# A change to a kernel

A Trainium2 kernel in raw Bass. Each change is traced through the code before it is run; then its result is given, and at the end why.

## The inputs

From the reference program:

~~~python
kernel_name = 'mk_perceiver_d1_seqx_r2_b3fb58'
~~~

The reference program's inputs, by name, type and shape:

~~~text
x: float32 [16, 64, 512]
ctx_1024: float32 [16, 512, 512]
L0_xattn_Wq1: float32 [512, 512]
L0_xattn_Wk1: float32 [512, 512]
L0_xattn_Wv1: float32 [512, 512]
L0_xattn_Wq2: float32 [512, 512]
L0_xattn_Wk2: float32 [512, 512]
L0_xattn_Wv2: float32 [512, 512]
L0_xattn_fc1_w: float32 [512, 512]
L0_xattn_fc1_b: float32 [512]
L0_xattn_fc2_w: float32 [512, 512]
L0_xattn_fc2_b: float32 [512]
L0_xattn_ln1_g: float32 [512]
L0_xattn_ln1_b: float32 [512]
L0_xattn_ln2_g: float32 [512]
L0_xattn_ln2_b: float32 [512]
L0_xattn_ln3_g: float32 [512]
L0_xattn_ln3_b: float32 [512]
L0_attn_W_in: float32 [512, 2048]
L0_attn_conv_w: float32 [1024, 4]
L0_attn_conv_b: float32 [1024]
L0_attn_W_xproj: float32 [1024, 48]
L0_attn_W_dt: float32 [16, 1024]
L0_attn_b_dt: float32 [1024]
L0_attn_A_log: float32 [16]
L0_attn_D_skip: float32 [16]
L0_attn_W_out: float32 [1024, 512]
L0_attn_ln_g: float32 [1024]
L0_attn_ln_b: float32 [1024]
L0_ffn_gate_w: float32 [512, 16]
L0_ffn_gate_b: float32 [16]
L0_ffn_ew1: float32 [16, 512, 1024]
L0_ffn_ew3: float32 [16, 512, 1024]
L0_ffn_ew2: float32 [16, 1024, 512]
L0_ffn_sw1: float32 [2, 512, 1024]
L0_ffn_sw3: float32 [2, 512, 1024]
L0_ffn_sw2: float32 [2, 1024, 512]
~~~

## The kernel

This version passes the check below. Parts that the changes do not touch are left out, as marked.

~~~python
import math
from collections import namedtuple
from contextlib import ExitStack
import concourse.bass as bass
from concourse import mybir
F32 = mybir.dt.float32
U32 = mybir.dt.uint32
ALU = mybir.AluOpType
ACT = mybir.ActivationFunctionType
AX = mybir.AxisListType
P = 128
D = 512
KD = D // P
NB = 16
L = 64
N = NB * L
NT = N // P
# ... lines 18 to 22 left out
C = 1024
MC = C // P
NS = 16
Q = 8
# ... lines 27 to 49 left out
def build_constants(nc, c, s_const):
    pool = nc.gpsimd
    n = [0]
    def put(ins, wait=False):
        ins.then_inc(s_const, 1)
# ... lines 55 to 76 left out
    put(pool.memset(c["causal"][L:P, 0:L], 1.0), wait=True)
# ... lines 78 to 87 left out
def attention(nc, d, c, sb, sem, ps, s_const, make_constants, xres, s_x, load_ahead, zero_rows, xfp):
# ... lines 89 to 101 left out
    fc1 = sb("fc1", [P, KD, D])
# ... lines 103 to 146 left out
    s_q_mm = sem("A_q_mm")
# ... lines 148 to 163 left out
    s_c = sem("A_c")
    s_z2 = sem("A_z2")
    s_x2 = sem("A_x2")
    s_tr2 = sem("A_tr2")
    s_uT = sem("A_uT")
    s_f1_mm = sem("A_f1_mm")
    s_h = sem("A_h")
    s_z3 = sem("A_z3")
    s_done = sem("A_done")
# ... lines 173 to 177 left out
    s_ownx = sem("A_ownx")
# ... lines 179 to 184 left out
    def sync(sp):
# ... lines 186 to 202 left out
        sp.dma_start(fc1[:], w_view(d["fc1_w"])).then_inc(s_w["rest"], 16)
# ... lines 204 to 218 left out
    def gpsimd(pool):
        n_const[0] = make_constants(pool, zeros)
        def rsqrt(n, t):
            pool.wait_ge(s_var[n], t + 1)
            nc.gpsimd.tensor_tensor(ve[n][:], mv[n][:, 1:2], c["eps"][:, 0:1], ALU.add).then_inc(s_ve[n], 1)
            pool.wait_ge(s_ve[n], t + 1)
            nc.gpsimd.tensor_tensor(rstd[n][:], ve[n][:], c["minus_half"][:, 0:1], ALU.pow).then_inc(s_rstd[n], 1)
        def prologue():
            rsqrt(0, 0)
            rsqrt(1, 0)
            rsqrt(0, 1)
        def biased(t):
            pool.wait_ge(s_x2, t + 1)
            if t > 0:
                pool.wait_ge(s_done, t)
            nc.gpsimd.tensor_tensor(x2b[:], x2[:], fc2_b[:], ALU.add).then_inc(s_x2b, 1)
        def prologue():
            rsqrt(0, 0)
# ... lines 237 to 249 stand in the diff
        return pieces(prologue=prologue, step=step, rsqrt=rsqrt, biased=biased)
    def tensor(pe):
# ... lines 252 to 328 left out
        def cross_values(t):
            pe.wait_ge(s_c, t + 1)
            for k in range(KD):
                mm = nc.tensor.matmul(ps[:, B_Z, :], cT[:, k, :], wv2[:, k, :], start=(k == 0), stop=(k == KD - 1))
            mm.then_inc(s_z2, 1)
        def x2_transposed(t):
            pe.wait_ge(s_x2, t + 1)
# ... lines 336 to 338 left out
        def hidden(t):
            pe.wait_ge(s_uT, t + 1)
            widths_out(B_F, fc1, uT, s_f1_mm)
        def feed_forward(t, ks):
            pe.wait_ge(s_h, 4 * t + 4)
            if t > 0:
                pe.wait_ge(s_ownx, 2 * t - 1)
            for k in ks:
                mm = nc.tensor.matmul(ps[:, B_Y, :], hT[:, k, :], fc2[:, k, :], start=(k == 0), stop=(k == KD - 1))
            if KD - 1 in ks:
                mm.then_inc(s_z3, 1)
# ... lines 350 to 401 left out
        return pieces(prologue=prologue, step=step, cross_energies=cross_energies, x2_transposed=x2_transposed,
                      keys_that_count=keys_that_count, contexts=contexts, contexts_transposed=contexts_transposed,
                      cross_probabilities_transposed=cross_probabilities_transposed, cross_values=cross_values,
                      hidden=hidden, feed_forward=feed_forward)
    def scalar(act):
# ... lines 407 to 413 left out
        def copy_of(s_ready, n, dst, bank, s_out):
            act.wait_ge(s_ready, n)
            nc.scalar.copy(flat(dst), ps[:, bank, :]).then_inc(s_out, 1)
# ... lines 417 to 426 left out
        def relu(t):
            act.wait_ge(s_f1_mm, t + 1)
            for m in range(KD):
                nc.scalar.activation(hT[:, m, :], ps[:, B_F, m * P:(m + 1) * P], ACT.Relu,
                                     bias=fc1_b[:, m:m + 1]).then_inc(s_h, 1)
# ... lines 432 to 443 left out
        def step(t, q, more):
            if t > 0:
                copy_of(s_tr2, t, uT, B_F, s_uT)
            if more:
                copy_of(s_tr, 2 * t + 3, tT, B_TR, s_tT)
            softmax(1, t)
            if more:
                copy_of(s_q_mm, 2 * t + 3, q1T, B_TR, s_q)
            copy_of(s_pT_mm[1], t + 1, pr2T, B_E2, s_pT[1])
            context_rows(t)
            if more:
                softmax(0, t + 1)
            if t > 0:
                relu(t - 1)
            copy_of(s_cT_mm, t + 1, cT, B_C, s_c)
            if more:
                probabilities(t + 1)
                copy_of(s_tr, 2 * t + 4, tT, B_TR, s_tT)
                copy_of(s_q_mm, 2 * t + 4, q2T[1 - q], B_TR, s_q)
# ... lines 463 to 468 left out
        return pieces(prologue=prologue, step=step, softmax=softmax, context_rows=context_rows, relu=relu,
                      x2_transposed=x2_transposed, contexts_transposed=contexts_transposed,
                      cross_probabilities_transposed=cross_probabilities_transposed)
    OWN_F, OWN_B, OWN_X = 5, 5, 2
    def vector(dve):
# ... lines 474 to 483 left out
        def affine(n, src, dst, t, s_own, count, s_out):
# ... lines 485 to 489 left out
            nc.vector.scalar_tensor_tensor(dst, dst, rstd[n][:], ln[:, 2 * n - 1, :], ALU.mult,
                                           ALU.add).then_inc(s_out, 1)
# ... lines 492 to 506 left out
        def mask(t):
# ... lines 508 to 511 left out
            dve.wait_ge(s_ownf, OWN_F * t + 1)
            nc.vector.scalar_tensor_tensor(msk1[:], msk1[:], BIG, ps[:, B_E, 0:P], ALU.mult,
                                           ALU.add).then_inc(s_ownf, 1)
            dve.wait_ge(s_ownf, OWN_F * t + 2)
            nc.vector.tensor_reduce(top[0][:], msk1[:], AX.X, ALU.max).then_inc(s_ownf, 1)
            dve.wait_ge(s_ownf, OWN_F * t + 3)
            nc.vector.tensor_scalar(nmx[0][:], top[0][:], -SCALE, None, ALU.mult).then_inc(s_bias[0], 1)
        def x1_sum(t, q):
            dve.wait_ge(s_exp[0], t + 1)
            nc.vector.reciprocal(rinv[0][:], rsum[0][:]).then_inc(s_ownf, 1)
            dve.wait_ge(s_ownf, OWN_F * t + 4)
            dve.wait_ge(s_z1, t + 1)
            nc.vector.scalar_tensor_tensor(x1[q][:], ps[:, B_V, :], rinv[0][:], xn[:], ALU.mult,
                                           ALU.add).then_inc(s_ownf, 1)
            dve.wait_ge(s_ownf, OWN_F * t + 5)
# ... lines 527 to 532 left out
        def cross_mask(t):
# ... lines 534 to 537 left out
            dve.wait_ge(s_ownb, OWN_B * t + 1)
            nc.vector.tensor_tensor(msk2[:], msk2[:], ps[:, B_E2, :], ALU.add).then_inc(s_ownb, 1)
            dve.wait_ge(s_ownb, OWN_B * t + 2)
            nc.vector.tensor_reduce(top[1][:], msk2[:], AX.X, ALU.max).then_inc(s_ownb, 1)
            dve.wait_ge(s_ownb, OWN_B * t + 3)
            nc.vector.tensor_scalar(nmx[1][:], top[1][:], -SCALE, None, ALU.mult).then_inc(s_bias[1], 1)
        def x2_sum(t, q):
            dve.wait_ge(s_exp[1], t + 1)
            nc.vector.reciprocal(rinv[1][:], rsum[1][:]).then_inc(s_ownb, 1)
            dve.wait_ge(s_ownb, OWN_B * t + 4)
            dve.wait_ge(s_z2, t + 1)
# ... lines 549 to 551 left out
            nc.vector.scalar_tensor_tensor(x2[:], ps[:, B_Z, :], rinv[1][:], x1[q][:], ALU.mult,
                                           ALU.add).then_inc(s_ownb, 1)
            dve.wait_ge(s_ownb, OWN_B * t + 5)
            statistics(2, x2[:])
            aggregate(2)
        def x3_sum(t):
            dve.wait_ge(s_x2b, t + 1)
            dve.wait_ge(s_z3, t + 1)
            nc.vector.tensor_tensor(x3[:], ps[:, B_Y, :], x2b[:], ALU.add).then_inc(s_ownx, 1)
            dve.wait_ge(s_ownx, OWN_X * t + 1)
            statistics(3, x3[:])
            aggregate(3)
        def result(t):
            affine(3, x3[:], x3[:], t, s_ownx, OWN_X * t + 2, s_y3)
            dve.wait_ge(s_y3, t + 1)
            nc.vector.tensor_tensor(xres[:, t, :], xres[:, t, :], x3[:], ALU.add).then_inc(s_done, 1)
            dve.wait_ge(s_done, t + 1)
        def prologue():
# ... lines 570 to 574 left out
            mask(0)
            x1_sum(0, 0)
            dve.wait_ge(s_w["ln"], 16 * 6)
# ... lines 578 to 584 stand in the diff
                count_keys(t + 1)
                mask(t + 1)
            if t >= 2:
                x3_sum(t - 2)
                result(t - 2)
            if more:
# ... lines 591 to 596 stand in the diff
                input_statistics(t + 2)
                input_norm(t + 2)
        def x2_normed(t, q):
            x2_sum(t, q)
            affine(2, x2[:], x2[:], t, s_gain2, t + 1, s_x2)
# ... lines 602 to 608 stand in the diff
    table = {}
    for t in range(2, NT):
        for place in places[t]:
            table[t, place] = len(table)
    assert len(table) == 2 * UN
    return table
def state_space(nc, d, c, sb, sem, ps, xres, w_in_a, s_w_in, xf_d, xfp, logits, s_xf_d, s_zero_d, load_ahead, a):
# ... lines 616 to 629 left out
    FIRST_PAIRS = 5
    unit = filler()
    NK = P // Q
# ... lines 633 to 640 left out
    chan = sb("chan", [P, MC, 9])
# ... lines 642 to 647 left out
    xe = sb("xe", [P, MC, 2, L + 3])
    zs = [sb(f"zs{q}", [P, MC, P]) for q in range(2)]
    xc = [sb(f"xc{q}", [P, MC, P]) for q in range(2)]
# ... lines 651 to 658 left out
    t0 = sb("t0", [P, MC, P])
    t1 = sb("t1", [P, MC, P])
    pos = sb("pos", [P, MC, P])
    dts = sb("dts", [P, MC, P])
    dec = sb("dec", [P, MC, P])
    v = [sb(f"v{a}", [P, MC, P]) for a in range(2)]
    tmp = sb("tmp", [P, MC, P])
    y = [sb(f"y{q}", [P, MC, P]) for q in range(2)]
    prod = [sb(f"prod{q}", [P, MC, P]) for q in range(2)]
    vend = sb("vend", [P, MC, P])
    b_rep = prod[1]
    vT = sb("vT", [P, C])
    st = sb("st", [P, MC, NK * NS])
# ... lines 672 to 700 left out
    s_xm = sem("B_xm")
    s_tr = sem("B_tr")
    s_xmT = sem("B_xmT")
# ... lines 704 to 710 stand in the diff
    s_bt_mm = sem("B_bt_mm")
    s_bt = sem("B_bt")
    s_dt_mm = sem("B_dt_mm")
# ... lines 714 to 717 left out
    s_cbw = sem("B_cbw")
# ... lines 719 to 747 left out
    s_out = sem("B_out")
# ... lines 749 to 753 left out
    s_front = sem("B_dve_front")
    s_chain = sem("B_dve_chain")
    s_back = sem("B_dve_back")
# ... lines 757 to 762 stand in the diff
        return ps[:, a:b, :].rearrange("p b n -> p (b n)")
    def sync(sp):
# ... lines 765 to 769 left out
        sp.wait_ge(a.s_q_mm, 2 * NT - 1)
        sp.dma_start(chan[:], d["chan"]).then_inc(s_chan, 16)
# ... lines 772 to 792 left out
        sp.wait_ge(a.s_done, NT)
# ... lines 794 to 803 left out
            sp.dma_start(xf_d[t * P:(t + 1) * P, :], xf[:]).then_inc(s_xf_d, 16)
            ring(t, 5)
# ... lines 806 to 811 stand in the diff
            pool.wait_ge(a.s_e[1], NT - 1)
            pool.memset(xe[:].rearrange("p m b t -> p (m b) t")[:, :, 0:3], 0.0).then_inc(s_zero, 1)
# ... lines 814 to 819 left out
            pool.memset(in_sequence[:].rearrange("p (a t) -> p a t", t=L)[:, :, 0:1], 0.0).then_inc(s_zero, 1)
        def rsqrt(n, t):
            pool.wait_ge(s_var[n], t + 1)
            nc.gpsimd.tensor_tensor(ve[n][:], mv[n][:, 1:2], c["eps"][:, 0:1], ALU.add).then_inc(s_ve[n], 1)
            pool.wait_ge(s_ve[n], t + 1)
            nc.gpsimd.tensor_tensor(rstd[n][:], ve[n][:], c["minus_half"][:, 0:1], ALU.pow).then_inc(s_rstd[n], 1)
        def pairs(t):
# ... lines 827 to 829 left out
        def b_by_chunk(t):
# ... lines 831 to 833 left out
        def chunk_products(t, q, distances):
# ... lines 835 to 837 left out
            for j in distances:
# ... lines 839 to 848 left out
                nc.gpsimd.tensor_tensor(
                    vend[:].rearrange("p m (k t) -> p (m k) t", t=Q)[:, :, Q - 1 - j:Q - j],
# ... lines 851 to 857 stand in the diff
        def step(t, q, more, more2):
            if t > 0:
                last_products(t, q)
            if more2:
                rsqrt(0, t + 2)
            if more:
                pairs(t + 1)
                pool.wait_ge(s_u_mm, 4 * t + 4)
                b_by_chunk(t + 1)
# ... lines 867 to 873 stand in the diff
            pe.wait_ge(s_brep, MC)
            for m in range(MC):
# ... lines 876 to 878 left out
        def input_transposed(t):
            pe.wait_ge(s_xm, t + 1)
            for k in range(KD):
                mm = nc.tensor.transpose(ps[:, B_TR, k * P:(k + 1) * P], xms[t][:, k * P:(k + 1) * P], c["ident"][:])
            mm.then_inc(s_tr, 1)
        def projection_in(t, j):
            banks = B_FIRST_XZ[t] if t < 2 else B_XZ
            if j == 0:
                pe.wait_ge(s_w_in, 16 * KD)
                pe.wait_ge(s_xmT, t + 1)
            for a in range(4):
                m = 4 * j + a
                for k in range(KD):
                    mm = nc.tensor.matmul(ps[:, banks[j], a * P:(a + 1) * P], w_in[k][:, m * P:(m + 1) * P],
                                          xmT[:, k, :], start=(k == 0), stop=(k == KD - 1))
            mm.then_inc(s_xz_mm, 1)
        def input_evicted(t, j):
            pe.wait_ge(s_xz, 4 * t + j + 1)
            if j < 2:
                pe.wait_ge(s_c0, MC * t + 4 * j + 4)
        def projection_x(t, q):
            pe.wait_ge(s_xc, t + 1)
            pe.wait_ge(s_w, N_W)
            if t == 0:
                pe.wait_ge(a.s_c, NT)
# ... lines 904 to 924 left out
        def pairs(t):
# ... lines 926 to 987 left out
        def output(t, q):
# ... lines 989 to 992 left out
            mm.then_inc(s_out, 1)
# ... lines 994 to 1066 left out
        return pieces(input_transposed=input_transposed, projection_in=projection_in, input_evicted=input_evicted,
                      projection_x=projection_x, time_steps=time_steps, pairs=pairs, offset_out=offset_out, step=step,
                      shared_down=shared_down)
    def scalar(act):
        def decay_rates():
            act.wait_ge(s_chan, 16)
            nc.scalar.activation(a_neg[:], chan[:, :, 5], ACT.Exp).then_inc(s_aexp, 1)
        def offset_in():
            act.wait_ge(a.s_z3, NT)
            for m in range(MC):
                nc.scalar.activation(b_rep[:, m, :], c["ones"][:], ACT.Identity,
                                     scale=chan[:, m, 8:9]).then_inc(s_brep, 1)
        def gains():
            act.wait_ge(s_bo_mm, 1)
            for m in range(MC):
                nc.scalar.activation(w_out[:, m, :], w_out[:, m, :], ACT.Identity,
                                     scale=chan[:, m, 7:8]).then_inc(s_gain, 1)
        def input_transposed(t):
            act.wait_ge(s_tr, t + 1)
            nc.scalar.copy(flat(xmT), ps[:, B_TR, :]).then_inc(s_xmT, 1)
        def projections_in(t, q, parts):
            for j in parts:
                act.wait_ge(s_xz_mm, 4 * t + j + 1)
                src = ps[:, (B_FIRST_XZ[t] if t < 2 else B_XZ)[j], :]
                if j < 2:
                    act.wait_ge(s_zero, 5)
                    nc.scalar.copy(xe[:, 4 * j:4 * j + 4].rearrange("p m b t -> p (m b) t")[:, :, 3:],
                                   src.rearrange("p (mb t) -> p mb t", t=L)).then_inc(s_xz, 1)
                    for a in range(4):
                        m = 4 * j + a
                        nc.scalar.activation(xc[q][:, m, :], src[:, a * P:(a + 1) * P], ACT.Identity,
                                             bias=chan[:, m, 4:5], scale=chan[:, m, 3:4]).then_inc(s_c0, 1)
# ... lines 1099 to 1106 stand in the diff
            nc.scalar.copy(bT, ps[32:32 + NS, pr_bank(t), 0:P]).then_inc(s_pr, 1)
            nc.scalar.copy(dtr[0:NS, :], ps[0:NS, pr_bank(t), 0:P]).then_inc(s_pr, 1)
            nc.scalar.copy(cTt, ps[64:64 + NS, pr_bank(t), 0:P]).then_inc(s_pr, 1)
            act.wait_ge(s_bt_mm, t + 1)
            nc.scalar.copy(btok[:], ps[:, bt_bank(t), 0:NS]).then_inc(s_bt, 1)
        def magnitudes(t):
            act.wait_ge(s_dt_mm, t + 1)
            nc.scalar.activation(flat(t0), banks(B_DT, B_DT + 2), ACT.Abs).then_inc(s_act, 1)
            nc.scalar.activation(flat(pos), banks(B_DT, B_DT + 2), ACT.Relu).then_inc(s_pos, 1)
        def softplus(t):
            nc.scalar.preload_act_table_set("natural_log_exp_and_others")
            act.wait_ge(s_act, 3 * t + 1)
            nc.scalar.activation(t0[:], t0[:], ACT.Exp, scale=-1.0).then_inc(s_act, 1)
            act.wait_ge(s_act, 3 * t + 2)
            nc.scalar.activation(t1[:], t0[:], ACT.Identity, bias=1.0).then_inc(s_act, 1)
            act.wait_ge(s_act, 3 * t + 3)
            if t > 0:
                act.wait_ge(s_v, 8 * t - 7)
            nc.scalar.activation(dts[:], t1[:], ACT.Ln).then_inc(s_ln, 1)
        def decays(t):
            act.wait_ge(s_aneg, 1)
            act.wait_ge(s_S, 2 * t + 2)
            for m in range(MC):
                nc.scalar.activation(dec[:, m, :], t1[:, m, :], ACT.Exp, scale=a_neg[:, m:m + 1]).then_inc(s_dec, 1)
        def pair_weights(t):
# ... lines 1132 to 1141 left out
        def left_at_chunk_end(t):
            for a in range(2):
                act.wait_ge(s_vT_mm, 2 * t + a + 1)
                nc.scalar.copy(vT[:, a * 512:(a + 1) * 512], ps[:, a, :]).then_inc(s_vT, 1)
        def chunk_updates(t):
            for a in range(4):
                act.wait_ge(s_u_mm, 4 * t + a + 1)
                nc.scalar.copy(st[:, 2 * a:2 * a + 2, :], ps[:, B_U[a], :].rearrange("p (m n) -> p m n", m=2)).then_inc(s_u, 1)
        def states_transposed(t):
            if t == 0:
                act.wait_ge(a.s_done, NT)
# ... lines 1153 to 1168 left out
        def step(t, q, more, more2):
            left_at_chunk_end(t)
            shared(t, 0)
            chunk_updates(t)
# ... lines 1173 to 1178 stand in the diff
            if more:
                decays(t + 1)
# ... lines 1181 to 1186 stand in the diff
                magnitudes(t + 2)
            squares(t, q)
            shared(t, 4)
            if more2:
                softplus(t + 2)
            shared(t, 5)
            if more2:
                projections_in(t + 2, q, [2])
            ffn_input_transposed(t)
            if more2:
# ... lines 1197 to 1216 stand in the diff
            done["chain"] += len(instructions)
            dve.wait_ge(s_chain, OWN_C * t + done["chain"])
        def back(t, *instructions):
            for ins in instructions:
                ins.then_inc(s_back, 1)
            done["back"] += len(instructions)
            dve.wait_ge(s_back, OWN_B * t + done["back"])
        def chunks(t):
            return t[:].rearrange("p m (k t) -> p (m k) t", t=Q)
# ... lines 1226 to 1233 left out
        def normalise(n, dst, t, s_out):
            dve.wait_ge(s_var[n], t + 1)
            dve.wait_ge(s_rstd[n], t + 1)
            nc.vector.tensor_scalar(dst[:], xres[:, t, :], mv[n][:, 0:1], rstd[n][:], ALU.subtract,
# ... lines 1238 to 1254 stand in the diff
        def states_wanted(t):
            dve.wait_ge(s_cr_mm, t + 1)
            nc.vector.tensor_tensor(cd[:], ps[:, cr_bank(t), 0:P].rearrange("p (b t) -> p b t", b=2),
                                    c["next_chunk"][:].rearrange("p k t -> p (k t)").unsqueeze(1).to_broadcast(
                                        [P, 2, L]), ALU.mult).then_inc(s_cd, 1)
# ... lines 1260 to 1269 stand in the diff
                nc.vector.tensor_tensor_scan(flat(t1)[:, o], in_sequence[:], flat(dts)[:, o], 0.0, ALU.mult,
                                             ALU.add).then_inc(s_S, 1)
            dve.wait_ge(s_xc, t + 1)
            nc.vector.tensor_tensor(v[0][:], dts[:], xc[q][:], ALU.mult).then_inc(s_v, 1)
        def inside_chunks(t, q, distances):
            def weight(j):
                return cbw[:, j, :].rearrange("p (k t) -> p k t", t=Q).unsqueeze(1)[:, :, :, j:Q].to_broadcast(
                    [P, MC, NK, Q - j])
            def four(t, j):
                return t[:].rearrange("p m (k t) -> p m k t", t=Q)[:, :, :, j:Q]
            for j in distances:
                if j == 0:
# ... lines 1282 to 1288 stand in the diff
                if j >= 2:
                    dve.wait_ge(s_vend, 8 * t + j - 1)
# ... lines 1291 to 1305 stand in the diff
            stk = st[:].rearrange("p m (b k n) -> p (m b) k n", b=2, k=Q)
            pck = prod[q][:].rearrange("p m (b k t) -> p (m b) k t", b=2, k=Q)
            for k in range(1, Q - 1):
                back(t, nc.vector.tensor_tensor(stmp, stk[:, :, k - 1, :],
                                                pck[:, :, k, Q - 1:Q].to_broadcast([P, 2 * MC, NS]), ALU.mult))
                add = nc.vector.tensor_tensor(stk[:, :, k, :], stk[:, :, k, :], stmp, ALU.add)
                if k < Q - 2:
                    back(t, add)
            add.then_inc(s_st, 1)
# ... lines 1315 to 1322 left out
        def centred(t, q):
            dve.wait_ge(s_mean, t + 1)
            dve.wait_ge(s_y, t + 1)
            nc.vector.tensor_tensor(y[q][:], y[q][:], ps[:, B_OUT, 0:P].unsqueeze(1).to_broadcast([P, MC, P]),
                                    ALU.subtract).then_inc(s_yc, 1)
        def output(t):
# ... lines 1329 to 1331 left out
            dve.wait_ge(s_out, t + 1)
# ... lines 1333 to 1347 left out
        def shared_added(p):
            dve.wait_ge(s_dn, UN * (p + 1))
            dve.wait_ge(s_xf, 2 * p + 2)
            for i in range(2):
                nc.vector.scalar_tensor_tensor(xres[:, 2 * p + i, :], ps[:, B_DOWN + i, :], 0.5, xres[:, 2 * p + i, :],
                                               ALU.mult, ALU.add).then_inc(s_yadd, 1)
        def first_inputs():
            for t in range(2):
                statistics(0, t)
                if t == 0:
                    dve.wait_ge(s_zero_d, 32)
                normalise(0, xms[t], t, s_xm)
        def decay_rates():
# ... lines 1361 to 1369 stand in the diff
            if more2:
                statistics(0, t + 2)
            offset_added(t)
            if more2:
                normalise(0, xms[t + 2], t + 2, s_xm)
            if more:
                softplus(t + 1)
            shared(t, 0)
            states(t, q)
            if more:
                running_sums(t + 1, 1 - q)
            if more2:
                convolution(t + 2, q, [0])
            shared(t, 1)
            if more2:
                convolution(t + 2, q, [1, 2])
            shared(t, 2)
            gated(t, q)
            if more:
                states_wanted(t + 1)
                inside_chunks(t + 1, 1 - q, [0])
            shared(t, 3)
            centred(t, q)
            if more:
                inside_chunks(t + 1, 1 - q, range(1, FIRST_PAIRS))
            shared(t, 4)
            output(t)
            shared(t, 5)
# ... lines 1398 to 1400 left out
        return pieces(first_inputs=first_inputs, decay_rates=decay_rates, convolution=convolution, softplus=softplus,
                      running_sums=running_sums, states_wanted=states_wanted, inside_chunks=inside_chunks,
                      offset_out=offset_out, chunks_finished=chunks_finished, step=step, last=last)
    return pieces(sync=sync, gpsimd=gpsimd, tensor=tensor, scalar=scalar, vector=vector)
def over(room, *parts):
    table, o, end = {}, room[0], room[0] + room[1]
    for name, size in parts:
        table[name] = o
        o += size
    assert o <= end, (parts, room)
    return table
def attention_rooms():
# ... lines 1413 to 1418 left out
    rooms, o = {}, 0
    for name, size in sizes:
        rooms[name] = (o, size)
        o += size
    return rooms, o
def state_space_places(rooms):
    def joined(*names):
        return rooms[names[0]][0], sum(rooms[n][1] for n in names)
    at = {}
    at.update(over(rooms["ctx_dk0"], ("w_in_b", 2048), ("w_x", 768), ("cb_w_dt", 1024), ("bd", 256)))
    at.update(over(rooms["ctx_kd0"], ("w_out", 4096)))
    at.update(over(rooms["ctx_dk1"], ("t0", 1024), ("t1", 1024), ("pos", 1024), ("dts", 1024)))
    at.update(over(rooms["ctx_kd1"], ("dec", 1024), ("v0", 1024), ("v1", 1024), ("cbw", 1024)))
    at.update(over(rooms["wqk0"], ("xe", 1072), ("bT_cT_dtr", 256), ("xf", 512), ("chan", 72), ("gate_w", 64),
                   ("a_neg", 8), ("btok", 16)))
# ... lines 1434 to 1447 stand in the diff
    at.update(over(rooms["key_index"], ("hT0", 256), ("hT1", 256)))
    return at
def pieces(**named):
    return namedtuple("Pieces", list(named))(**named)
def attention_and_state_space(nc, d, c, s_const, make_constants, xres, s_x, load_w_in, zero_rows, w_in_a, s_w_in, xf_d, xfp,
                              logits, s_xf_d, s_zero_d, load_first):
    sems = []
    with ExitStack() as ctx:
        def sem(name):
            s = nc.alloc_semaphore(name)
            sems.append(s)
            return s
        rooms, size = attention_rooms()
        arena = ctx.enter_context(nc.sbuf_tensor("arena", [P, size], F32))
# ... lines 1462 to 1472 left out
        a = attention(nc, d, c, placed("A", {n: o for n, (o, _) in rooms.items()}), sem, ps, s_const, make_constants, xres,
                      s_x, load_w_in, zero_rows, xfp)
        b = state_space(nc, d, c, placed("B", state_space_places(rooms)), sem, ps, xres, w_in_a, s_w_in, xf_d, xfp, logits,
                        s_xf_d, s_zero_d, load_first, a)
        block = ctx.enter_context(nc.Block())
        Z = NT - 1
# ... lines 1479 to 1483 left out
            b.sync(sp)
        @block.gpsimd
# ... lines 1486 to 1504 stand in the diff
                B.step(*flags(t))
        @block.tensor
        def _(pe):
            A, B = a.tensor(pe), b.tensor(pe)
# ... lines 1509 to 1516 stand in the diff
            A.cross_probabilities_transposed(Z)
            B.projection_in(0, 1)
# ... lines 1519 to 1532 stand in the diff
            A.feed_forward(Z - 1, range(KD))
            A.x2_transposed(Z)
            B.input_evicted(0, 3)
            B.projection_in(1, 1)
            A.hidden(Z)
            B.input_evicted(1, 0)
            B.projection_in(1, 2)
            A.feed_forward(Z, range(KD))
            B.projection_in(1, 3)
# ... lines 1542 to 1547 left out
            pe.wait_ge(a.s_ownx, 2 * NT - 1)
# ... lines 1549 to 1552 left out
        def _(act):
            A, B = a.scalar(act), b.scalar(act)
            A.prologue()
            for t in range(Z):
                A.step(t, t % 2, True)
            B.decay_rates()
            B.input_transposed(0)
            A.x2_transposed(Z - 1)
            A.softmax(1, Z)
            A.cross_probabilities_transposed(Z)
            B.projections_in(0, 0, [0, 1])
# ... lines 1564 to 1581 stand in the diff
            B.projections_in(1, 1, [3])
            B.convolved(1, 1)
# ... lines 1584 to 1614 stand in the diff
            A.result(Z)
            for t in range(NT):
# ... lines 1617 to 1620 left out
def ffn_block(nc, d, c, xres, xf_d, xfp, w13_first, s_first, xs_d, ys_d, logits, gate_b, s_gb, s_zero_d,
              sides, queue_d):
    with ExitStack() as ctx:
        def sb(name, shape, dt=F32):
            return ctx.enter_context(nc.sbuf_tensor("C_" + name, shape, dt))
        def sem(name):
            return ctx.enter_context(nc.semaphore(name))
        ps = ctx.enter_context(nc.psum_tensor("psC", [P, 8, 512], F32))
        TH = 512
        REST = CAP - P
# ... lines 1631 to 1944 left out
        def _(dve):
            done = [0]
            def own(*instructions):
                for ins in instructions:
                    ins.then_inc(s_r, 1)
# ... lines 1950 to 1975 left out
            def rank_row(r):
# ... lines 1977 to 1984 left out
                ins = []
# ... lines 1986 to 2028 left out
            def expert(q, e):
# ... lines 2030 to 2036 left out
                for g in range(1, 4):
                    dve.wait_ge(s_fold, 3 * e + g)
                    add = nc.vector.tensor_tensor(yor[q], ps[g * REST:(g + 1) * REST, 7, :], yor[q], ALU.add)
# ... lines 2040 to 2070 left out
        def sem(name):
            return ctx.enter_context(nc.semaphore(name))
# ... lines 2073 to 2116 left out
def kernel(**inputs):
# ... lines 2118 to 2127 left out
    chan = np.stack([by_channel(a["L0_attn_conv_w"][:, j]) for j in range(4)] + [
# ... lines 2129 to 2157 left out
~~~

## The check

Each version is built for the chip and then run in the instruction-level simulator with its race detector on. The run must end, and the outputs must be finite and agree with the reference within bounds. A version can fail by a data race, a semaphore race, a deadlock, NaN or inf, wrong values, a read of memory that it has not written, or a refusal by the build. The simulator fills memory that was never written with NaN and refuses most reads of bytes that still belong to an earlier tile. The race detector takes semaphore waits and drains, with what follows from them, as order. Queue order serves between TensorE's matmuls and transposes, except in the row-tile case below; on another engine it does not order a compute instruction's write after an earlier compute instruction's read, whatever the distance. It also counts as data races, when nothing orders them, two engines on one PSUM bank and 32-partition quadrant, reads included; two matmuls from different row tiles of one tiling mode into one bank and quadrant; and two Pool instructions in which different Q7 cores both read or both write the same 16 partitions, the cores being counted from each operand's start partition. A wait on an engine's compute instruction covers its earlier compute instructions. Most reads of SBUF or PSUM bytes last written under another tensor's name are refused, padding included.

## Change 1, to the kernel above

~~~diff
--- before.py
+++ after.py
@@ -237,13 +237,15 @@
             rsqrt(1, 0)
             rsqrt(0, 1)
             pool.wait_ge(s_w["rest"], 16 * 5)
-        def step(t, q, more):
+        def step(t, q, more, beside=None):
             if t >= 2:
                 rsqrt(3, t - 2)
             if t >= 1:
                 biased(t - 1)
             if more:
                 rsqrt(1, t + 1)
+            if beside:
+                beside()
             rsqrt(2, t)
             if t + 2 < NT:
                 rsqrt(0, t + 2)
@@ -578,7 +580,7 @@
             affine(1, x1[0][:], x1[0][:], 0, s_gain1, 1, s_x1)
             input_statistics(1)
             input_norm(1)
-        def step(t, q, more):
+        def step(t, q, more, beside=None):
             count_cross_keys(t)
             cross_mask(t)
             if more:
@@ -591,6 +593,8 @@
                 values(t + 1)
                 x1_sum(t + 1, 1 - q)
                 affine(1, x1[1 - q][:], x1[1 - q][:], t + 1, s_gain1, t + 2, s_x1)
+            if beside:
+                beside()
             x2_sum(t, q)
             affine(2, x2[:], x2[:], t, s_gain2, t + 1, s_x2)
             if t + 2 < NT:
@@ -602,7 +606,7 @@
         return pieces(prologue=prologue, step=step, count_cross_keys=count_cross_keys, cross_mask=cross_mask,
                       x2_normed=x2_normed, x3_sum=x3_sum, result=result)
     return pieces(sync=sync, gpsimd=gpsimd, tensor=tensor, scalar=scalar, vector=vector, s_e=s_e, s_c_mm=s_c_mm,
-                  s_q_mm=s_q_mm, s_c=s_c, s_f1_mm=s_f1_mm, s_z3=s_z3, s_done=s_done, s_ownx=s_ownx)
+                  s_q_mm=s_q_mm, s_c=s_c, s_x2=s_x2, s_z2=s_z2, s_z3=s_z3, s_done=s_done, s_ownx=s_ownx)
 def filler():
     places = {t: range(1, 6) for t in (2, 3, 5, 6)}
     places[4] = places[7] = range(6)
@@ -704,7 +708,9 @@
     s_xz_mm = sem("B_xz_mm")
     s_xz = sem("B_xz")
     s_c0 = sem("B_conv_first")
+    s_tap = sem("B_tap")
     s_conv = sem("B_conv")
+    s_skip = sem("B_skip")
     s_xc = sem("B_xc")
     s_pr_mm = sem("B_pr_mm")
     s_pr = sem("B_pr")
@@ -757,6 +763,10 @@
     s_passed = sem("B_waits_passed")
     def stand_alone(eng):
         eng.sem_inc(s_passed, 1)
+    def taps_apart(t):
+        return ((), ((2, vT[:].rearrange("p (m t) -> p m t", m=MC)),))[t] if t < 2 else ((1, t0), (2, pos))
+    def fronts(t):
+        return 3 + (2 * MC if t < 2 else MC + 1)
     def flat(t):
         return t[:].rearrange("p m t -> p (m t)")
     def banks(a, b):
@@ -806,6 +816,9 @@
         sp.wait_ge(s_xf_d, 16 * NT)
     N_W = 16 * 3
     def gpsimd(pool):
+        def first_rsqrts():
+            rsqrt(0, 0)
+            rsqrt(0, 1)
         def cleared():
             pool.wait_ge(a.s_q_mm, 2 * NT)
             pool.wait_ge(a.s_e[0], NT)
@@ -851,7 +864,7 @@
                     v[j % 2][:].rearrange("p m (k t) -> p (m k) t", t=Q)[:, :, Q - 1:Q], one,
                     ALU.mult).then_inc(s_vend, 1)
         def first_products():
-            pool.wait_ge(a.s_f1_mm, NT)
+            pool.wait_ge(a.s_x2, NT)
             chunk_products(0, 0, range(FIRST_PAIRS))
         def last_products(t, q):
             chunk_products(t, q, range(FIRST_PAIRS, Q))
@@ -867,7 +880,7 @@
                 chunk_products(t + 1, 1 - q, range(FIRST_PAIRS))
             rsqrt(1, t)
             rsqrt(2, t)
-        return pieces(cleared=cleared, rsqrt=rsqrt, pairs=pairs, b_by_chunk=b_by_chunk, first_products=first_products,
+        return pieces(first_rsqrts=first_rsqrts, cleared=cleared, pairs=pairs, b_by_chunk=b_by_chunk, first_products=first_products,
                       last_products=last_products, step=step)
     def tensor(pe):
         def offset_out():
@@ -1099,8 +1112,25 @@
                 else:
                     nc.scalar.activation(zs[q][:, 4 * j - 8:4 * j - 4, :].rearrange("p m t -> p (m t)"), src,
                                          ACT.Silu).then_inc(s_xz, 1)
+        def taps(t):
+            if t >= 2:
+                act.wait_ge(s_front, sum(fronts(i) for i in range(t)))
+            for j, apart in taps_apart(t):
+                act.wait_ge(s_xz, 4 * t + 2)
+                for m in range(MC):
+                    nc.scalar.activation(apart[:, m, :].rearrange("p (b t) -> p b t", b=2), xe[:, m, :, j:j + L],
+                                         ACT.Identity, scale=chan[:, m, j:j + 1]).then_inc(s_tap, 1)
+        def skips(t, q):
+            act.wait_ge(s_xc, t + 1)
+            if t == 0:
+                act.wait_ge(a.s_z2, NT)
+            elif t >= 2:
+                act.wait_ge(s_out, t - 1)
+            for m in range(MC):
+                nc.scalar.activation(y[q][:, m, :], xc[q][:, m, :], ACT.Identity,
+                                     scale=chan[:, m, 6:7]).then_inc(s_skip, 1)
         def convolved(t, q):
-            act.wait_ge(s_conv, MC * t + MC)
+            act.wait_ge(s_conv, MC + t)
             nc.scalar.activation(xc[q][:], xc[q][:], ACT.Silu).then_inc(s_xc, 1)
         def projection_x(t):
             act.wait_ge(s_pr_mm, t + 1)
@@ -1173,6 +1203,9 @@
             if more2:
                 input_transposed(t + 2)
                 projections_in(t + 2, q, [0, 1])
+                taps(t + 2)
+            if more:
+                skips(t + 1, 1 - q)
             shared(t, 1)
             states_transposed(t)
             shared(t, 2)
@@ -1181,6 +1214,8 @@
                 pair_weights(t + 1)
             if more2:
                 convolved(t + 2, q)
+            if t == 0:
+                gains()
             shared(t, 3)
             if more2:
                 projection_x(t + 2)
@@ -1197,20 +1232,20 @@
                 projections_in(t + 2, q, [3])
             router(t)
         return pieces(decay_rates=decay_rates, input_transposed=input_transposed, projections_in=projections_in,
-                      convolved=convolved, projection_x=projection_x, magnitudes=magnitudes, softplus=softplus,
-                      pair_weights=pair_weights, decays=decays, offset_in=offset_in, gains=gains, step=step)
-    OWN_F, OWN_C, OWN_B = 2 * MC + 3, 2 * Q - 1 + MC, 2 * (Q - 2) + 3
+                      convolved=convolved, projection_x=projection_x, magnitudes=magnitudes, softplus=softplus, taps=taps, skips=skips,
+                      pair_weights=pair_weights, decays=decays, offset_in=offset_in, step=step)
+    OWN_C, OWN_B = 2 * Q, 2 * (Q - 2) + 3
     def vector(dve):
         def offset_out():
             dve.wait_ge(s_bo_mm, 1)
             nc.vector.tensor_copy(b_out[:], ps[:, B_OFFSET, :]).then_inc(s_bo, 1)
             dve.wait_ge(s_bo, 1)
         done = {"front": 0, "chain": 0, "back": 0}
-        def front(t, *instructions):
+        def front(*instructions):
             for ins in instructions:
                 ins.then_inc(s_front, 1)
             done["front"] += len(instructions)
-            dve.wait_ge(s_front, OWN_F * t + done["front"])
+            dve.wait_ge(s_front, done["front"])
         def chain(t, *instructions):
             for ins in instructions:
                 ins.then_inc(s_chain, 1)
@@ -1238,17 +1273,25 @@
                                     ALU.mult).then_inc(s_out, 1)
         def convolution(t, q, taps):
             if 0 in taps:
-                done["front"] = 0
                 dve.wait_ge(s_chan, 16)
                 dve.wait_ge(s_xz, 4 * t + 2)
                 dve.wait_ge(s_c0, MC * t + MC)
             def out(m):
                 return xc[q][:, m, :].rearrange("p (b t) -> p b t", b=2)
+            apart = dict(taps_apart(t))
             for j in taps:
+                if j in apart:
+                    dve.wait_ge(s_tap, MC * (2 * t - 3 + j if t > 1 else 1))
+                    add = nc.vector.tensor_tensor(xc[q][:], xc[q][:], apart[j][:], ALU.add)
+                    if j < 2:
+                        front(add)
+                    else:
+                        add.then_inc(s_conv, 1)
+                    continue
                 ins = [nc.vector.scalar_tensor_tensor(out(m), xe[:, m, :, j:j + L], chan[:, m, j:j + 1], out(m),
                                                       ALU.mult, ALU.add) for m in range(MC)]
                 if j < 2:
-                    front(t, *ins)
+                    front(*ins)
                 else:
                     for x in ins:
                         x.then_inc(s_conv, 1)
@@ -1260,10 +1303,10 @@
         def softplus(t):
             dve.wait_ge(s_pos, t + 1)
             dve.wait_ge(s_ln, t + 1)
-            front(t, nc.vector.scalar_tensor_tensor(t0[:], t1[:], 1.0, t0[:], ALU.subtract, ALU.subtract),
+            front(nc.vector.scalar_tensor_tensor(t0[:], t1[:], 1.0, t0[:], ALU.subtract, ALU.subtract),
                   nc.vector.tensor_tensor(dts[:], pos[:], dts[:], ALU.add))
-            front(t, nc.vector.tensor_tensor(dts[:], dts[:], t0[:], ALU.subtract))
-            assert done["front"] == OWN_F, done
+            front(nc.vector.tensor_tensor(dts[:], dts[:], t0[:], ALU.subtract))
+            assert done["front"] == sum(fronts(i) for i in range(t + 1)), done
         def running_sums(t, q):
             for a in range(2):
                 o = slice(a * C // 2, (a + 1) * C // 2)
@@ -1282,7 +1325,9 @@
                     done["chain"] = 0
                     dve.wait_ge(s_v, 8 * t + 1)
                     dve.wait_ge(s_cbw, t + 1)
-                    chain(t, nc.vector.tensor_tensor(four(y[q], 0), four(v[0], 0), weight(0), ALU.mult))
+                    chain(t, nc.vector.tensor_tensor(four(tmp, 0), four(v[0], 0), weight(0), ALU.mult))
+                    dve.wait_ge(s_skip, MC * (t + 1))
+                    chain(t, nc.vector.tensor_tensor(y[q][:], y[q][:], tmp[:], ALU.add))
                     dve.wait_ge(s_dec, 8 * t + 8)
                     continue
                 new, old = v[j % 2], v[(j - 1) % 2]
@@ -1291,15 +1336,9 @@
                 nc.vector.tensor_tensor(chunks(new)[:, :, j:Q], chunks(dec)[:, :, j:Q],
                                         chunks(old)[:, :, j - 1:Q - 1], ALU.mult).then_inc(s_v, 1)
                 dve.wait_ge(s_v, 8 * t + j + 1)
-                if t == 0:
-                    dve.wait_ge(a.s_f1_mm, NT)
                 chain(t, nc.vector.tensor_tensor(four(tmp, j), four(new, j), weight(j), ALU.mult))
                 chain(t, nc.vector.tensor_tensor(chunks(y[q])[:, :, j:Q], chunks(y[q])[:, :, j:Q],
                                                  chunks(tmp)[:, :, j:Q], ALU.add))
-        def skip(t, q):
-            chain(t, *[nc.vector.scalar_tensor_tensor(y[q][:, m, :], xc[q][:, m, :], chan[:, m, 6:7], y[q][:, m, :],
-                                                      ALU.mult, ALU.add) for m in range(MC)])
-            done["chain"] = 0
         def states(t, q):
             dve.wait_ge(s_u, 4 * t + 4)
             dve.wait_ge(s_prod, 8 * t + 8)
@@ -1361,9 +1400,9 @@
             dve.wait_ge(s_aexp, 1)
             nc.vector.tensor_scalar(a_neg[:], a_neg[:], -1.0, None, ALU.mult).then_inc(s_aneg, 1)
         def chunks_finished(t, q):
-            done["chain"] = 2 * FIRST_PAIRS - 1
+            done["chain"] = 2 * FIRST_PAIRS
             inside_chunks(t, q, range(FIRST_PAIRS, Q))
-            skip(t, q)
+            done["chain"] = 0
         def step(t, q, more, more2):
             if t > 0:
                 chunks_finished(t, q)
@@ -1434,14 +1473,14 @@
     at.update(over(rooms["wqk1"], ("xc0", 1024), ("zs0", 1024)))
     at.update(over(rooms["wv1"], ("xc1", 1024), ("zs1", 1024)))
     at.update(over(rooms["wv2"], ("y0", 1024), ("prod0", 1024)))
-    at.update(over(rooms["fc1"], ("vend", 1024), ("tmp", 1024)))
+    at.update(over(rooms["fc1"], ("st", 2048)))
     at.update(over(rooms["fc2"], ("prod1", 1024), ("y1", 1024)))
     at.update(over(rooms["ln_gb"], ("stT", 2048), ("xfp1", 1024)))
     at.update(over(rooms["xn"], ("b_out", 512)))
     at.update(over(rooms["tT"], ("xmT", 512)))
     at.update(over(rooms["q1T"], ("in_sequence", 512)))
     at.update(over(rooms["v1"], ("xm", 512)))
-    at.update(over(joined("x1_0", "x1_1", "q2T_0", "q2T_1"), ("st", 2048)))
+    at.update(over(joined("x1_0", "x1_1", "q2T_0", "q2T_1"), ("vend", 1024), ("tmp", 1024)))
     at.update(over(joined("msk2", "pr2"), ("vT", 1024)))
     at.update(over(joined("pr2T", "x2", "x2b", "uT"), ("w13r0", 1024), ("w13r1", 1024)))
     at.update(over(joined("fc2_b", "causal", "same_batch", "first_row", "key_in_batch"), ("w2r0", 512), ("w2r1", 512)))
@@ -1486,19 +1525,18 @@
         def _(pool):
             A, B = a.gpsimd(pool), b.gpsimd(pool)
             A.prologue()
-            for t in range(Z):
+            for t in range(Z - 1):
                 A.step(t, t % 2, True)
-            B.rsqrt(0, 0)
-            B.rsqrt(0, 1)
+            A.step(Z - 1, (Z - 1) % 2, True, B.first_rsqrts)
             B.cleared()
             A.rsqrt(3, Z - 2)
             A.biased(Z - 1)
             B.pairs(0)
             A.rsqrt(2, Z)
             B.b_by_chunk(0)
+            B.first_products()
             A.rsqrt(3, Z - 1)
             A.biased(Z)
-            B.first_products()
             B.last_products(0, 0)
             A.rsqrt(3, Z)
             for t in range(NT):
@@ -1509,8 +1547,8 @@
             A.prologue()
             for t in range(Z):
                 A.step(t, t % 2, True)
+            B.input_transposed(0)
             A.cross_energies(Z, Z % 2)
-            B.input_transposed(0)
             A.x2_transposed(Z - 1)
             A.keys_that_count(1, Z)
             B.projection_in(0, 0)
@@ -1519,14 +1557,14 @@
             A.contexts(Z, Z % 2, range(KS))
             B.input_evicted(0, 0)
             B.projection_in(0, 2)
-            A.hidden(Z - 1)
+            B.input_evicted(0, 1)
+            B.projection_in(0, 3)
             A.contexts_transposed(Z)
             B.projection_x(0, 0)
-            B.input_evicted(0, 1)
-            B.projection_in(0, 3)
             B.time_steps(0)
+            A.cross_values(Z)
+            A.hidden(Z - 1)
             B.input_transposed(1)
-            A.cross_values(Z)
             B.input_evicted(0, 2)
             B.projection_in(1, 0)
             B.pairs(0)
@@ -1564,18 +1602,20 @@
             A.context_rows(Z)
             B.projections_in(0, 0, [2])
             B.convolved(0, 0)
-            A.relu(Z - 1)
+            B.projections_in(0, 0, [3])
             A.contexts_transposed(Z)
             B.projection_x(0)
-            B.projections_in(0, 0, [3])
             B.magnitudes(0)
+            B.softplus(0)
+            B.skips(0, 0)
+            A.relu(Z - 1)
             B.input_transposed(1)
-            B.softplus(0)
             B.projections_in(1, 1, [0])
             B.pair_weights(0)
+            B.decays(0)
             A.x2_transposed(Z)
-            B.decays(0)
             B.projections_in(1, 1, [1])
+            B.taps(1)
             A.relu(Z)
             B.projections_in(1, 1, [2])
             B.offset_in()
@@ -1584,31 +1624,29 @@
             B.projection_x(1)
             B.magnitudes(1)
             B.softplus(1)
-            B.gains()
             for t in range(NT):
                 B.step(*flags(t))
         @block.vector
         def _(dve):
             A, B = a.vector(dve), b.vector(dve)
             A.prologue()
-            for t in range(Z):
+            for t in range(Z - 1):
                 A.step(t, t % 2, True)
-            B.first_inputs()
+            A.step(Z - 1, (Z - 1) % 2, True, B.first_inputs)
             A.count_cross_keys(Z)
             A.cross_mask(Z)
             A.x3_sum(Z - 2)
             A.result(Z - 2)
             B.decay_rates()
             B.convolution(0, 0, range(3))
-            A.x2_normed(Z, Z % 2)
             B.softplus(0)
             B.running_sums(0, 0)
+            A.x2_normed(Z, Z % 2)
             B.states_wanted(0)
-            B.inside_chunks(0, 0, [0])
+            B.inside_chunks(0, 0, range(5))
             A.x3_sum(Z - 1)
             A.result(Z - 1)
             B.convolution(1, 1, range(3))
-            B.inside_chunks(0, 0, range(1, 5))
             B.offset_out()
             B.chunks_finished(0, 0)
             A.x3_sum(Z)
~~~

### Trace

1. Hunks in order.
- A's `step` on Pool and Vector gains `beside`; the exports drop `s_f1_mm` and add `s_x2`, `s_z2`.
- New `s_tap`, `s_skip`, `taps_apart`, `fronts`, `first_rsqrts`. `first_products` waits on `a.s_x2`.
- ScalarE gains `taps` (reads `xe`, writes `vT`, `t0` or `pos`) and `skips` (writes `y[q]`). `convolved` waits for `MC + t`. `gains` moves into step 0.
- VectorE: `s_front` becomes cumulative, `OWN_C = 2 * Q`, j = 0 goes through `tmp`, `skip` goes.
- `st` moves to the room of `fc1`; `vend` and `tmp` move to those of `x1_*` and `q2T_*`.
- The queues of GpSimd, TensorE, ScalarE and VectorE are reordered around tile Z = 7. On TensorE, `B.input_transposed(0)` moves above `A.cross_energies(Z)`, and `hidden(Z - 1)` moves below `cross_values(Z)`.

2. Do the counts on `s_front` agree? Tiles 0 and 1 give 16 from taps 0 and 1 plus 3 from `softplus`, 19 each. A later tile gives 8 + 1 + 3 = 12. `fronts` returns 19, 19, 12. The order is convolution(0), softplus(0), convolution(1), softplus(1), so the assert sees 19, 38, 50. They agree.

3. `s_conv`: tile 0 gives 8, each later tile 1, so `MC + t` is 8, 9, 10. `s_tap`: tile 1 gives 8; tile 2 raises it to 16, then 24. The waits are 8 for t = 1, `8 * (4 - 3 + 1)` = 16 and 24 for t = 2, and 32 for t = 3, j = 1. Exact.

4. Chain: j = 0 gives 2 and j = 1..7 give 14, in all 16 = `OWN_C`. `chunks_finished` resumes at 10, which is 2 + 4·2. Exact.

5. Can `taps` overwrite bytes still in use? For t ≥ 2 it waits for the front total through tile t − 1, hence for VectorE's last reads of `t0` and `pos`. `magnitudes(t)` rewrites them only after `convolved(t)` has waited for the tap adds. For t = 1 the target is `vT`, over `msk2` and `pr2`; ScalarE has by then waited for the TensorE transposes of pr2(7), which follow its softmax, and in `A.contexts_transposed(Z)` for `s_cT_mm` ≥ 8, which follows TensorE's last read of that room. The later write of `xe` follows `convolved`, whose `s_conv` follows `s_tap`. These close by semaphores, not by ScalarE queue order.

6. Is `y[q]` free for `skips`? Tile 0 waits `a.s_z2` ≥ 8, the last read of `wv2`. Tile 1 uses the room of `fc2`, and `offset_in` has already waited `a.s_z3` ≥ 8. Tile t ≥ 2 waits `s_out` ≥ t − 1, the output of tile t − 2. VectorE adds into `y` only after `s_skip` ≥ 8(t + 1), and that also covers the read of `xc` before its next rewrite.

7. Moved rooms. `vend` lies over x1: Pool waits `a.s_x2` ≥ 8, after x2_sum(7) read x1. `tmp` lies over q2T: VectorE's `cross_mask(Z)` consumes the energies of tile 7 before the first write of `tmp`, which fills it wholly. `st` lies over fc1: `relu(Z)` waits `s_f1_mm` ≥ 8 before `chunk_updates(0)`. All covered; the removed `a.s_f1_mm` waits guarded the old rooms.

8. Is there a cycle? VectorE's `first_inputs` needs `first_rsqrts`, which Pool issues after rsqrt(1, 7) and before rsqrt(2, 6); VectorE has the same order. `first_products` needs x2(7), whose rsqrt(2, 7) is earlier on Pool. TensorE reaches `cross_values(Z)` before `hidden(Z - 1)`, so skips(0) gets `s_z2` = 8 before ScalarE reaches relu(6). `gains` in step 0 needs only `s_bo_mm` and earlier ScalarE work, which precedes what output(0) can wait for through `centred(0)`. No cycle in printed lines.

9. Is the bank of the moved `B.input_transposed(0)` free? It does `pe.wait_ge(s_xm, t + 1)` and then transposes into `ps[:, B_TR, ...]`. In A's ScalarE step 6, the last use of a bank of that name is `copy_of(s_q_mm, 2 * t + 4, q2T[1 - q], B_TR, s_q)`, that is, `s_q_mm` ≥ 16 followed by a read of B_TR. The transpose must follow that read.

10. What does `s_xm` ≥ 1 imply? VectorE issues `affine(1, ..., 7, ...)`, then `beside()`, which is `first_inputs`: statistics and normalise of tile 0, waiting on Pool's rsqrt and on `s_zero_d`. The q2T(7) copy lies downstream of that same affine: x1(7), its transpose, the tT copy, the projection, the q2T copy. Nothing printed in `first_inputs` waits for that copy. `x2_sum(6, 0)`, which formerly stood before `first_inputs`, now stands after it.

11. Does TensorE have another wait for the copy? In the old order `A.cross_energies(Z)` came first; it reads q2T(7), so it had to wait for ScalarE's `s_q`, and that wait also protected B_TR. Now it follows the transpose. TensorE's own projection into B_TR comes before the copy, so queue order on TensorE gives nothing. `feed_forward` and `cross_values` of step 6 wait on `s_h` and `s_c`, raised by relu(5) and the cT copy; both precede the q2T copy in ScalarE's step, so neither covers it. The tail of A's TensorE step is left out, as are the definitions of the bank numbers, so a wait on `s_q` there or a different bank for B cannot be excluded.

12. On the printed lines, ScalarE's read of B_TR and TensorE's write of B_TR meet with no semaphore between them. The Trainium skill's page "PSUM — Partial Sum Buffer" says the hardware does not arbitrate between two engines on one bank and quadrant: it raises a collision, and colliding reads mostly return wrong data. The statistics and normalise may delay the transpose in practice, but such a delay is not an order for the detector.

13. Remaining places. `projection_in(0, 3)` now follows `input_evicted(0, 1)` directly, before `contexts_transposed(Z)`, and `time_steps(0)` comes before `hidden(Z - 1)`; their bank numbers are left out. The second `xms` tile's room is left out too. `xm` lies in the room of v1; `x1_sum(7)` has by then waited `s_z1` ≥ 8. The new ScalarE operands are SBUF tiles with `[P, 1]` scales, which is legal.

14. Weighing: counts, rooms and queue cycles close. The one exposed access is the early transpose into B_TR, whose former guard was the wait in `cross_energies(Z)`. It would be met at the hand-over from A to B, before any value is compared. The forecast is a data race on that PSUM bank, with doubt left by the unseen bank numbers and step tail.

Verdict before the run: it fails with a data race (chance of passing: 41 in 100).

### Result

The version passed the check. It also gave the right result on a Trainium2 chip.

## Why change 1 passed

A near version failed with a data race:

~~~text
RaceCondition: Single-core race (core 0)
READ(arena) without proper synchronization with prior op WRITE(arena) which is DVE instruction #283, but this READ is only synchronized with DVE instructions through #275.
Prior Instruction I-6102 : DVE TensorTensor wait:S[B_cbw]>=1 out=[dt.float32@arena_set+25600:[[40448, 128], [1, 1024]]] in=[dt.float32@arena_set+13312:[[40448, 128], [1, 1024]], dt.float32@arena_set+15360:[[40448, 128], [0, 8], [1, 128]]] op=AluOpType.mult  update:S[B_dve_chain]++1
[cut]
~~~

From that version to this one (the hunks that bear on the fault; 18 others are left out):

~~~diff
--- before.py
+++ after.py
@@ -1328,6 +1337,4 @@
                                         chunks(old)[:, :, j - 1:Q - 1], ALU.mult).then_inc(s_v, 1)
                 dve.wait_ge(s_v, 8 * t + j + 1)
-                if t == 0:
-                    dve.wait_ge(a.s_f1_mm, NT)
                 chain(t, nc.vector.tensor_tensor(four(tmp, j), four(new, j), weight(j), ALU.mult))
                 chain(t, nc.vector.tensor_tensor(chunks(y[q])[:, :, j:Q], chunks(y[q])[:, :, j:Q],
@@ -1467,5 +1474,5 @@
     at.update(over(rooms["wv1"], ("xc1", 1024), ("zs1", 1024)))
     at.update(over(rooms["wv2"], ("y0", 1024), ("prod0", 1024)))
-    at.update(over(rooms["fc1"], ("vend", 1024), ("tmp", 1024)))
+    at.update(over(rooms["fc1"], ("st", 2048)))
     at.update(over(rooms["fc2"], ("prod1", 1024), ("y1", 1024)))
     at.update(over(rooms["ln_gb"], ("stT", 2048), ("xfp1", 1024)))
@@ -1474,5 +1481,5 @@
     at.update(over(rooms["q1T"], ("in_sequence", 512)))
     at.update(over(rooms["v1"], ("xm", 512)))
-    at.update(over(joined("x1_0", "x1_1", "q2T_0", "q2T_1"), ("st", 2048)))
+    at.update(over(joined("x1_0", "x1_1", "q2T_0", "q2T_1"), ("vend", 1024), ("tmp", 1024)))
     at.update(over(joined("msk2", "pr2"), ("vT", 1024)))
     at.update(over(joined("pr2T", "x2", "x2b", "uT"), ("w13r0", 1024), ("w13r1", 1024)))
~~~

The easiest place to break is the new early write `tensor_tensor(four(tmp, 0), four(v[0], 0), weight(0), ALU.mult)`. The near version kept `rooms["fc1"], ("vend", 1024), ("tmp", 1024)`, and its only printed guard on VectorE, `dve.wait_ge(a.s_f1_mm, NT)`, stood after the `continue` that ends j = 0.

I-6102 is that multiply: `v0` at 13312, `cbw` at 15360, output at 25600, waiting `B_cbw` ≥ 1. The message does not name the reader; it is likely a `hidden(Z)` matmul reading `fc1`, which nothing ordered with the write.

Here `("vend", 1024), ("tmp", 1024)` lie over `x1` and `q2T`. On VectorE, `A.x2_normed(Z, Z % 2)` precedes `inside_chunks(0, 0, range(5))`, and its `dve.wait_ge(s_z2, t + 1)` is 8 at t = 7. `cross_values(7)` follows `cross_energies(7)` on TensorE, so the last read of `q2T` is covered. The deciding rule is the check's: a wait on an engine's compute instruction covers its earlier compute instructions.

`st` now lies over `fc1`, and ScalarE's `relu(Z)` waits `s_f1_mm` ≥ 8 before `chunk_updates(0)`. `vend` is guarded by `pool.wait_ge(a.s_x2, NT)`. In `inside_chunks`, the passing kernel before the change wrote `tmp` only for j ≥ 1, after the `s_f1_mm` wait.

The trace in hindsight. Steps 9, 12 and 14 went wrong, and step 11 leaned on step 9; what step 10 says of `first_inputs` holds. Step 9 took `B_TR` in `transpose(ps[:, B_TR, ...` and in `copy_of(s_q_mm, 2 * t + 4, q2T[1 - q], B_TR, s_q)` to be one bank on the strength of the name. They sit in two functions, `state_space` and `attention`, and no printed line gives either number. Step 11 admitted this and the unseen step tail, yet step 12 rested on "no semaphore between them" in the printed lines, and step 14 made the forecast a data race. The pass shows no unordered conflict, but not whether a different bank or a wait prevents it. The printed code could not settle that pair, so it supported only a doubt.

Step 7 reached the right rooms and closed them, but for `tmp` it leaned on `cross_mask`, whose opening lines are left out. The printed `dve.wait_ge(s_z2, t + 1)` inside `x2_normed` closes it outright. Steps 2 to 4 recount correctly.

To carry over. When a change makes a scratch tile's first write earlier, check that the wait guarding its reused room still precedes that write, including on a `continue` path. A shared bank name in two functions is not evidence of a shared bank.
